# A change to a kernel

A Trainium2 kernel in raw Bass. Each change is traced through the code before it is run; then its result is given, and at the end why.

## The inputs

From the reference program:

~~~python
kernel_name = 'mk_gnn_preln_d4_gnn_r32_cd4fd2'
~~~

The reference program's inputs, by name, type and shape:

~~~text
x: float32 [3125, 64]
src: int32 [53125]
dst: int32 [53125]
edge_attr_64: float32 [53125, 64]
edge_weight: float32 [53125]
L1_gnn_W: float32 [64, 64]
L1_gnn_b: float32 [64]
L2_gnn_W_self: float32 [64, 64]
L2_gnn_W_neigh: float32 [64, 64]
L3_gnn_msg_W1: float32 [192, 128]
L3_gnn_msg_b1: float32 [128]
L3_gnn_msg_W2: float32 [128, 64]
L3_gnn_msg_b2: float32 [64]
L3_gnn_node_W1: float32 [128, 128]
L3_gnn_node_b1: float32 [128]
L3_gnn_node_W2: float32 [128, 64]
L3_gnn_node_b2: float32 [64]
L3_gnn_ln_scale: float32 [64]
L3_gnn_ln_offset: float32 [64]
~~~

## The kernel

This version passes the check below. Parts that the changes do not touch are left out, as marked.

~~~python
from contextlib import ExitStack
import concourse.bass as bass
from concourse import mybir
F32 = mybir.dt.float32
F16 = mybir.dt.float16
BF16 = mybir.dt.bfloat16
I32 = mybir.dt.int32
ALU = mybir.AluOpType
ACT = mybir.ActivationFunctionType
AX = mybir.AxisListType
N = 3125
E = 53125
D = 64
HID = 128
P = 128
# ... lines 16 to 18 left out
T = -(-E // P)
# ... lines 20 to 24 left out
ROUNDS = -(-NC // 4)
# ... lines 26 to 32 left out
PAIRS = T // 2
PW = 20
PC = NC * PW
PS = 8
# ... lines 37 to 39 left out
ITB = PAIRS // PS
# ... lines 41 to 45 left out
TK = T + KC
# ... lines 47 to 51 left out
HIGH = -(-N // SPAN)
# ... lines 53 to 65 left out
NB = (T - IT1 * Q * G) // (2 * PS)
T1 = IT1 * Q * G
SC = PS * PW
SS = 16
KEYS = 3224
SUMS1 = Q * IT1 + PS * NB
# ... lines 72 to 92 left out
assert len(SUM_AT) == Q * IT1 and max(SUM_AT) < NB * Q
# ... lines 94 to 107 left out
assert {c for b in EARLY_AT for c in EARLY_AT[b] if b <= NB - 4} == {*range(READY[0]), *range(SIDE, SIDE + READY[1])}
assert max(EARLY_AT) == NB - 3 and (NB - 1) % 2 == 1
assert PAIRS == PS * ITB and AW % 2 == 0 and AW >= WIDE and THR >= NC
# ... lines 111 to 113 left out
def general_path(nc, sem, base_row, x, src, dst, edge_attr, edge_weight, w1, b1, w2s, w2n, mw1, mb1, mw2, mb2,
                 nw1, nb1, nw2, nb2, ln_scale, ln_offset, out):
    with ExitStack() as ctx:
        def sb(name, shape, dt=F32):
            return ctx.enter_context(nc.sbuf_tensor(name, shape, dt))
        table = nc.dram_tensor("general_table", [N, D], F32, kind="Internal").ap()
        pr_table = nc.dram_tensor("general_pr_table", [N + W, HID], F32, kind="Internal").ap()
        drel_flat = nc.dram_tensor("general_drel_flat", [T * P], F32, kind="Internal").ap()
# ... lines 122 to 185 left out
        ld_edges, ld_x, ld_w = sem("ld_edges"), sem("ld_x"), sem("ld_w")
        fills = sem("fills")
# ... lines 188 to 211 left out
        ev = sem
        def on_sync(sp):
            sp.dma_start(xs[:, :, :], x.rearrange("(p c) d -> p c d", c=NC)).then_inc(ld_x, 16)
# ... lines 215 to 227 left out
            for a, b in loads:
                sp.dma_start(a, b).then_inc(ld_w, 16)
# ... lines 230 to 232 left out
            sp.wait_ge(fills, 7)
# ... lines 234 to 241 left out
            def l3_loads(it, q, base, edges):
                sp.wait_ge(seg_done[q], 1 + PASS_L3 * IT + it)
                if edges == G * P:
                    sp.dma_start(X[:, q, :, D:2 * D],
                                 edge_attr[bass.ds(base * P, G * P), :].rearrange("(j e) d -> e j d", e=P)).then_inc(edges_loaded[q], 16)
# ... lines 247 to 253 left out
                sp.dma_start(drel_bc[:, q, :], drel_flat[bass.ds(base * P, G * P)].partition_broadcast(P)).then_inc(drel_loaded[q], 16)
                _, nodes = nc.values_load_multi_w_load_instructions(
                    base_row[0:1, bass.ds(base, G)], engines=[sp.engine], min_val=0, max_val=N - 1,
                    skip_runtime_bounds_check_because="dst holds node numbers")
                for j in range(G):
                    sp.dma_start(prw[:, q, j, :], pr_table[bass.ds(nodes[j], W), :]).then_inc(prw_loaded[q], 16)
            with sp.Fori(0, IT - 1) as it:
# ... lines 261 to 267 left out
        def on_gpsimd(pool):
# ... lines 269 to 275 left out
            pool.affine_select(out=ident[:, :], in_=ident[:, :], compare_op=ALU.not_equal, fill=1.0,
                               base=0, pattern=[[-1, P]], channel_multiplier=1).then_inc(fills, 1)
            pool.tensor_copy(iota_row[:, :], iota_i[:, :]).then_inc(fills, 1)
            pool.tensor_copy(iota_p[:, :], iota_ip[:, :]).then_inc(fills, 1)
            pool.memset(ones_row[:, :], 1.0).then_inc(fills, 1)
            pool.memset(neg_half[:, :], -0.5).then_inc(fills, 1)
            pool.memset(ow[:, :, :, :], 1.0).then_inc(fills, 1)
            pool.memset(X[:, :, :, :], 0.0).then_inc(fills, 1)
# ... lines 284 to 286 left out
            def gathers(g):
                pool.wait_ge(table_stored, 16 * (g + 1))
                with pool.Fori(0, IT) as it:
                    for q in range(Q):
                        pool.wait_ge(idx_ready[q], g * IT + it + 1)
                        pool.wait_ge(seg_done[q], 1 + (g + 1) * IT + it)
                        pool.sem_inc(gathers_begun, 1)
# ... lines 294 to 297 left out
            pool.wait_ge(fills, 7)
# ... lines 299 to 316 left out
        def on_scalar(act):
            for free in x_t_ready + hid_ready + msg_ready:
                act.sem_inc(free, 1)
            def copy_idx(n, g, it, q):
                act.wait_ge(seg_done[q], 1 + n)
                nc.scalar.copy(idx[:, q, :], src_i[:, bass.ds(it * (Q * G) + q * G, G)]).then_inc(idx_ready[q], 1)
            act.wait_ge(ev("edge_cols"), 3)
            act.wait_ge(fills, 7)
            with act.Fori(0, IT) as it:
                for q in range(Q):
                    act.wait_ge(seg_done[q], 1 + it)
                    nc.scalar.copy(ow[:, q, :, 1], wcol[:, bass.ds(it * (Q * G) + q * G, G)]).then_inc(ev(f"ow_ready{q}"), 1)
            for g in range(5):
                with act.Fori(0, IT) as it:
# ... lines 331 to 342 left out
            act.sem_inc(ev("pr_ready"), 1)
            with act.Fori(0, IT) as it:
# ... lines 345 to 373 left out
        def on_tensor(pe):
            for free in seg_done + hid_done + msg_done:
                pe.sem_inc(free, 1)
            def edge_pass(n0, lhs, more=None):
                with pe.Fori(0, IT) as it:
# ... lines 379 to 406 left out
            pe.wait_ge(fills, 7)
# ... lines 408 to 413 left out
            pe.wait_ge(ld_w, 16 * 20)
# ... lines 415 to 429 left out
            turn_acc("sum_ps3")
            pe.wait_ge(ev("conv1_in"), 1)
# ... lines 432 to 462 left out
            with pe.Fori(0, IT) as it:
# ... lines 464 to 522 left out
        def on_vector(dve):
            dve.sem_inc(acc_step, Q * G)
# ... lines 525 to 551 left out
            def edge_pass(n, weighted=False, acc=acc_t, rows=D, l3=False):
                with dve.Fori(0, IT) as it:
                    for q in range(Q):
                        base = it * (Q * G) + q * G
                        dve.wait_ge(seg_done[q], 1 + n * IT + it)
                        for j in range(G):
                            t = base + j
                            if weighted:
                                op = dve.tensor_scalar(onehot[:, q, j, :], iota_row[:, :], drel[:, bass.ds(t, 1)], wcol[:, bass.ds(t, 1)],
                                                       ALU.is_equal, ALU.mult)
                            else:
                                op = dve.tensor_scalar(onehot[:, q, j, :], iota_row[:, :], drel[:, bass.ds(t, 1)], None, ALU.is_equal)
# ... lines 564 to 567 left out
                    for q in range(Q):
                        base = it * (Q * G) + q * G
                        bank = q % 2 if l3 else q
                        _, nodes = nc.values_load_multi_w_load_instructions(
                            base_row[0:1, bass.ds(base, G)], engines=[dve.engine], min_val=0, max_val=N - 1,
                            skip_runtime_bounds_check_because="dst holds node numbers")
                        dve.wait_ge(seg_done[q], 1 + n * IT + it + 1)
                        for j in range(G):
                            dve.wait_ge(acc_step, Q * G + n * T + base + j)
                            window = acc[:, bass.ds(nodes[j], W)]
# ... lines 578 to 590 left out
            dve.wait_ge(ld_x, 16)
            dve.wait_ge(fills, 7)
# ... lines 593 to 613 left out
            for g in range(3):
                clear_acc()
                dve.sem_inc(table_ready, 1)
# ... lines 617 to 628 left out
            dve.sem_inc(table_ready, 1)
            edge_pass(PASS_L1, weighted=True)
            dve.wait_ge(ev("sum_ps3"), 1)
            dve.wait_ge(table_stored, 16 * 4)
            dve.tensor_tensor(cur[:, :, :], cur[:, :, :], big_nodes, ALU.add).then_inc(ev("conv1_in"), 1)
# ... lines 634 to 645 left out
            dve.sem_inc(table_ready, 1)
            dve.sem_inc(ev("h_L2"), 1)
# ... lines 648 to 659 left out
            dve.sem_inc(table_ready, 1)
            dve.sem_inc(ev("h_L3"), 1)
            edge_pass(PASS_L3, l3=True)
            dve.wait_ge(ev("y1_used"), ROUNDS)
            link(dve.tensor_tensor(total[:, :, :], big_nodes, per_feature(nb2_bc), ALU.add))
            normalize(cur[:, :, :], total[:, :, :])
            link(dve.tensor_tensor(cur[:, :, :], cur[:, :, :], per_feature(scale_bc), ALU.mult))
            link(dve.tensor_tensor(cur[:, :, :], cur[:, :, :], per_feature(offset_bc), ALU.add))
            link(dve.tensor_tensor(hs[:, :, :], hs[:, :, :], cur[:, :, :], ALU.add))
            dve.tensor_tensor(xs[:, :, :], xs[:, :, :], hs[:, :, :], ALU.add).then_inc(ev("out_ready"), 1)
        return {'sync': on_sync, 'gpsimd': on_gpsimd, 'scalar': on_scalar, 'tensor': on_tensor, 'vector': on_vector}
def dense_path(nc, sem, base_row, pair_row, x, src, dst, edge_attr, edge_weight, w1, b1, w2s, w2n, mw1, mb1, mw2, mb2,
               nw1, nb1, nw2, nb2, ln_scale, ln_offset, out):
    with ExitStack() as ctx:
        def sb(name, shape, dt=F32):
            return ctx.enter_context(nc.sbuf_tensor(name, shape, dt))
        table = nc.dram_tensor("table", [NPAD, D], F32, kind="Internal").ap()
# ... lines 677 to 682 stand in the diff
        carved = {"prep": 0, "l3": 0}
        def carve(phase, n):
            at = carved[phase]
            carved[phase] = at + n
            assert at + n <= NC * AW // 2
            return a_words[:, at:at + n]
        raw_dst, raw_src, raw_w = (carve("prep", 4 * P) for _ in range(3))
        group_base, pair_base, next_base = (carve("prep", 4).bitcast(I32) for _ in range(3))
        assert carved["prep"] <= EARLY
        raw_dst, raw_src = raw_dst.bitcast(I32), raw_src.bitcast(I32)
        src_lo, src_hi = (carve("prep", 4 * P).bitcast(I32) for _ in range(2))
        drel_t, src_t, dst_t, key_r_t, key_l_t, key_b_t, key_rest = (carve("prep", 4 * P) for _ in range(7))
        src_low = carve("prep", 4 * P).bitcast(I32)
        drel_16, low_16 = (carve("prep", 2 * P).bitcast(F16) for _ in range(2))
# ... lines 697 to 707 left out
        iota_8 = sb("iota_8", [P, P, 8], F16)
        iota_r = sb("iota_r", [P, PC], F16)
        chunk_start = sb("chunk_start", [P, NC])
        ones = sb("ones", [P, 1])
        odd = sb("odd", [P, 1], I32)
# ... lines 713 to 732 left out
        small = pair[:, 3 * TK:NC * D].bitcast(F16)
        key_b = small[:, 0:PAIRS]
        xs_h = xs[:, 0:NC - 1, :].rearrange("p c d -> p (c d)").bitcast(F16)
# ... lines 736 to 755 left out
        acc_h = acc_mem[:, :].bitcast(F16)
        hot_l_at = 8 * PC
        keys_at = hot_l_at + 2 * 8 * P
        hot_l = [m.rearrange("p (v k) -> p v k", k=8) for m in
# ... lines 760 to 762 left out
        key_l = acc_h[:, 2 * (KEYS + TK):2 * (KEYS + TK) + T]
        assert keys_at // 2 + THR <= KEYS and N + GW <= NPAD <= KEYS and RP <= P
        half = NC * 2 * D
        x_parts = [m.bitcast(F16)[:, 0:half].rearrange("p (s k d) -> p s k d", k=2, d=D)
                   for m in (acc_mem[:, 0:half // 2], pair[:, 0:half // 2])]
        sums_t = acc_mem[:, half // 2:half // 2 + 2 * 4 * P].rearrange("p (r e) -> p r e", r=2)
        acc_t = acc_mem[0:D, :]
        h_t = acc_mem[D:2 * D, 0:NPAD]
        cur_h = cur[:, :, :].rearrange("p c d -> p (c d)").bitcast(F16)
# ... lines 772 to 786 left out
        drel_bc = carve("l3", Q * G * P // 2)[0:RP, :].bitcast(F16).rearrange("p (q e) -> p q e", q=Q)
# ... lines 788 to 794 left out
        h_parts = carve("l3", NC * D).bitcast(F16).rearrange("p (k c f) -> p k c f", k=2, f=D)
        keys = carve("l3", NM * P // 2).bitcast(F16).rearrange("p (u e) -> p u e", u=NM)
        hot_low = carve("l3", NM * 2 * P).bitcast(F16).rearrange("p (u m e) -> p u m e", u=NM, m=4)
        chunk_of = carve("l3", NM * (HIGH + 1)).rearrange("p (u s) -> p u s", u=NM)[:, :, 0:HIGH]
        picked = carve("l3", HIGH * D).rearrange("p (s f) -> p s f", f=D)
# ... lines 800 to 813 left out
        early_parts = [m.rearrange("p (s k d) -> p s k d", k=2, d=D) for m in
                       (iota_8[:, :, :].rearrange("p a k -> p (a k)"), acc_mem[:, KEYS:KEYS + 8 * D].bitcast(F16))]
        late_parts = cur_h[:, 0:len(LATE_CHUNKS) * 2 * D].rearrange("p (s k d) -> p s k d", k=2, d=D)
        turn2_at = len(LATE_CHUNKS) * D
        turn2_ring = cur[:, :, :].rearrange("p c d -> p (c d)")[:, turn2_at:turn2_at + 2 * 4 * P].rearrange("p (r e) -> p r e", r=2)
        assert turn2_at + 2 * 4 * P <= NC * D and KEYS + 8 * D <= (8 * PC + 2 * 8 * P + 4 * TK) // 2
        def part3(s):
            if s in LATE_CHUNKS:
                return late_parts[:, LATE_CHUNKS.index(s), :, :]
            return early_parts[s >= SIDE][:, s - SIDE * (s >= SIDE), :, :]
        def spare(n):
            return wcol[:, 0:n * D].rearrange("p (c d) -> p c d", d=D)
        spilled_words = a_words[:, SS * AW // 2:]
        spill = nc.dram_tensor("spilled_adjacency", [P, NC - SS, AW], F16, kind="Internal").ap()
        place = [0]
        def carve1(n):
            at = place[0]
            place[0] = at + n
# ... lines 832 to 842 stand in the diff
        seg = ctx.enter_context(nc.psum_tensor("seg", [P, 4, 512], F32))
        big_nodes = big[:, :, :].rearrange("p a b -> p (a b)")[:, 0:NC * D].rearrange("p (c d) -> p c d", d=D)
        banks = [big[:, b, :] for b in range(4)] + [seg[:, b, :] for b in range(4)]
        ld_edges, ld_x, ld_w, ld_l3 = sem("dense_ld_edges"), sem("dense_ld_x"), sem("dense_ld_w"), sem("ld_l3")
        fills = sem("dense_fills")
        pads = sem("dense_pads")
        drel_stored = sem("drel_stored")
        lanes_ready, hot_r_ready = sem("lanes_ready"), sem("hot_r_ready")
# ... lines 851 to 856 stand in the diff
        edges_loaded = [sem(f"edges_loaded{q}") for q in range(Q)]
        drel_loaded = [sem(f"drel_loaded{q}") for q in range(Q)]
        prw_loaded = [sem(f"prw_loaded{q}") for q in range(Q)]
        onehot_t_ready = [sem(f"onehot_t_ready{q}") for q in range(Q)]
        transposed = [sem(f"transposed{r}") for r in range(2)]
        x_t_ready = [sem(f"x_t_ready{r}") for r in range(2)]
        hid_done = [sem(f"hid_done{r}") for r in range(2)]
        hid_ready = [sem(f"hid_ready{r}") for r in range(2)]
        msg_done = [sem(f"msg_done{r}") for r in range(2)]
        msg_ready = [sem(f"msg_ready{r}") for r in range(2)]
        acc_step = sem("acc_step")
        dve_chain = sem("dve_chain")
        pool_chain = sem("pool_chain")
        table_ready, table_stored = sem("table_ready"), sem("table_stored")
        tail_loaded = sem("tail_loaded")
        ev = sem
# ... lines 873 to 889 left out
        def load_nodes(eng, row, at, n, top):
            _, v = nc.values_load_multi_w_load_instructions(
                row[0:1, bass.ds(at, n)], engines=[eng.engine], min_val=0, max_val=top,
# ... lines 893 to 899 left out
        def tile_widths(dve):
            dve.tensor_scalar(odd[:, :], iota_43[:, :], 1, None, ALU.bitwise_and).then_inc(ev("widths_ready"), 1)
            dve.wait_ge(ev("widths_ready"), 1)
            dve.tensor_scalar(shift[:, :], odd[:, :], float(SHIFT), None, ALU.mult).then_inc(ev("widths_ready"), 1)
            dve.tensor_scalar(width[:, :], odd[:, :], float(SECOND - FIRST), float(FIRST), ALU.mult, ALU.add).then_inc(ev("widths_ready"), 1)
        def load_edges(sp):
# ... lines 906 to 913 left out
            sp.dma_start(xs[:, 0:NC - 1, :], x[0:(NC - 1) * P, :].rearrange("(c p) d -> p c d", p=P)).then_inc(ld_x, 16)
            sp.wait_ge(ev("x_padded"), 1)
            sp.dma_start(xs[0:LASTN, NC - 1, :], x[(NC - 1) * P:N, :]).then_inc(ld_x, 16)
            for a, b in ((w1_sb[0:D, :], w1), (w1_sb[D:2 * D, :], w1), (w2_cat[:, 0:D], w2n), (w2_cat[:, D:2 * D], w2s),
                         (b1_bc[:, :], b1.partition_broadcast(P))):
                sp.dma_start(a, b).then_inc(ld_w, 16)
        def early_done(eng):
            eng.wait_ge(ld_edges, 13 * 16)
            eng.wait_ge(bases_loaded, 8 * 16)
            eng.wait_ge(ld_x, 32)
            eng.wait_ge(ld_w, 16 * 5)
            eng.wait_ge(fills, FILLS)
        def load_bases(act):
            act.wait_ge(pads, 4)
            for c in range(4):
                tiles = min(P, T - c * P)
                act.dma_start(pair_base[0:tiles, c:c + 1],
                              bass.AP(dst.tensor, c * P * P, [[2 * P, tiles // 2], [0, 2], [1, 1]]),
                              allow_slow_non_contiguous=True).then_inc(bases_loaded, 16)
                after = min(P, T - 1 - c * P)
                act.dma_start(next_base[0:after, c:c + 1],
                              bass.AP(dst.tensor, (c * P + 1) * P, [[P, after], [1, 1]]),
                              allow_slow_non_contiguous=True).then_inc(bases_loaded, 16)
            load_rows(act, raw_w, edge_weight)
            act.wait_ge(fills, FILLS - 1)
            nc.scalar.copy(st_d[:, 0:1], ones[:, :]).then_inc(fills, 1)
        def on_sync(sp):
            for many, rows, flat in ((1, drel_16, drel_flat), (2, low_16, low_flat)):
                sp.wait_ge(ev("rows_16_ready"), many)
# ... lines 943 to 956 stand in the diff
            sp.wait_ge(ev("parts_ready"), len(PIECES) + 2 * ROUNDS + 3)
            sp.wait_ge(table_ready, 3)
            sp.dma_start(table_nodes[:, HALVES[0], :], hs[:, HALVES[0], :]).then_inc(table_stored, 16)
            sp.wait_ge(ev("adjacency_over"), 1)
            sp.dma_start(mw1_r, mw1[D:2 * D, :]).then_inc(ev("mw1_r_loaded"), 16)
            for a, b in ((mw1_se[0:D, :], mw1[0:D, :]), (mw1_se[D:2 * D, :], mw1[2 * D:3 * D, :]),
                         (mb1_sb, mb1.rearrange("(p a) -> p a", a=1)), (mw2_sb, mw2),
                         (nw1_ah[0:D, :], nw1[D:2 * D, :]), (nw1_ah[D:2 * D, :], nw1[0:D, :]),
                         (nb1_sb, nb1.rearrange("(p a) -> p a", a=1)), (nw2_sb, nw2),
                         (nb2_bc, nb2.partition_broadcast(P)),
                         (scale_bc, ln_scale.partition_broadcast(P)), (offset_bc, ln_offset.partition_broadcast(P)),
                         *((mb2_sb[r * D:(r + 1) * D, :], mb2.rearrange("(p a) -> p a", a=1)) for r in range(2))):
                sp.dma_start(a, b).then_inc(ld_l3, 16)
            sp.wait_ge(table_ready, 4)
            sp.dma_start(table_nodes[:, HALVES[1], :], hs[:, HALVES[1], :]).then_inc(table_stored, 16)
            def load_keys(m, tile, u):
                sp.wait_ge(senders_ready, m + 1)
                sp.dma_start(keys[:, u, :], low_flat[bass.ds(tile * P, P)].partition_broadcast(P)).then_inc(keys_loaded[u], 16)
# ... lines 975 to 978 left out
            def edge_loads(it, q, base, edges):
                sp.wait_ge(hid_done[q % 2], 1 + 2 * it + q // 2)
                if edges == G * P:
                    sp.dma_start(X[:, q, :, D:2 * D],
                                 edge_attr[bass.ds(base * P, G * P), :].rearrange("(j e) d -> e j d", e=P)).then_inc(edges_loaded[q], 16)
# ... lines 984 to 990 left out
                sp.dma_start(drel_bc[:, q, :], drel_flat[bass.ds(base * P, G * P)].partition_broadcast(RP)).then_inc(drel_loaded[q], 16)
            def node_loads(q, base):
                node = load_nodes(sp, base_row, base, 1, N - 1)[0]
                sp.dma_start(prw[:, q, :], pr_table[bass.ds(node, GW), :].rearrange("r (k h) -> (r k) h", k=3)).then_inc(prw_loaded[q], 16)
            sp.wait_ge(drel_stored, 64)
            sp.wait_ge(ev("x_cleared"), 1)
# ... lines 997 to 1007 left out
            with sp.Fori(1, IT - 1) as it:
# ... lines 1009 to 1025 left out
        def pad_edges(pool):
# ... lines 1027 to 1035 left out
            pool.affine_select(out=ident[:, :], in_=ident[:, :], compare_op=ALU.not_equal, fill=1.0,
                               base=0, pattern=[[-1, P]], channel_multiplier=1).then_inc(fills, 1)
            for tile, pattern, per_partition in (
                    (starts, [[SUB, THR]], 0), (iota_p[:, :], [[1, 1]], 1), (iota_8[:, :, :], [[1, P], [0, 8]], 0),
                    (iota_43[:, :], [[1, 1]], 43), (iota_r[:, :], [[1, PC]], 0), (chunk_start[:, :], [[P, NC]], 0)):
                pool.iota(tile, pattern, base=0, channel_multiplier=per_partition,
                          allow_small_or_imprecise_dtypes=True).then_inc(fills, 1)
            pool.memset(ones[:, :], 1.0).then_inc(fills, 1)
            pool.memset(hot_l[1], 0.0).then_inc(fills, 1)
        def on_gpsimd(pool):
# ... lines 1046 to 1093 left out
            pool.sem_inc(ev("w_parts_ready"), 1)
# ... lines 1095 to 1097 left out
            def chunk_distance(c):
                firsts = load_nodes(pool, first_row, c * SUBS, SUBS, T)
                pool.wait_ge(hot_d_ready, c)
                for u in range(SUBS):
                    pool.tensor_tensor(rel[:, u * KS:(u + 1) * KS], dst_c[:, bass.ds(firsts[u], KS)],
                                       chunk_start[:, bass.ds(c, 1)].broadcast_to([P, KS]), ALU.subtract).then_inc(ev("rel_ready"), 1)
                pool.wait_ge(hot_d_used, c)
                for u in range(SUBS):
                    pool.tensor_copy(w_near[:, u * KS:(u + 1) * KS, :], w_parts[:, bass.ds(firsts[u], KS), :]).then_inc(ev("w_near_ready"), 1)
            chunk_distance(0)
            with pool.Fori(1, NC) as c:
# ... lines 1109 to 1118 left out
            pool.memset(X[:, Q - 1, :, :], 0.0).then_inc(ev("x_cleared"), 1)
            pool.iota(iota_4, [[P, 4]], base=0, channel_multiplier=1, allow_small_or_imprecise_dtypes=True).then_inc(ev("chooser_ready"), 1)
            pool.wait_ge(ev("x_cleared"), 1)
# ... lines 1122 to 1124 left out
        def steps(eng, stages, between=lambda s: None):
            longest = max(lag for lag, _ in stages)
# ... lines 1127 to 1133 left out
            with eng.Fori(peeled, IT) as it:
# ... lines 1135 to 1141 left out
        def on_scalar(act):
            for free in x_t_ready + hid_ready + msg_ready:
                act.sem_inc(free, 1)
            act.sem_inc(window_kept, 4)
# ... lines 1146 to 1148 left out
            nc.scalar.copy(drel_16, drel_t).then_inc(ev("rows_16_ready"), 1)
# ... lines 1150 to 1152 left out
            act.wait_ge(ev("src_low_ready"), 1)
            nc.scalar.copy(low_16, src_low).then_inc(ev("rows_16_ready"), 1)
# ... lines 1155 to 1160 left out
            nc.scalar.activation(cur[:, :, :], total, ACT.Square).then_inc(ev("squares0"), 1)
            act.wait_ge(ev("edges_cleared"), 1)
            def keep_windows(it, degrees):
                bases = load_nodes(act, pair_row, it * PS, PS, N - 1)
                for k in range(PS):
                    act.wait_ge(window_built, it * PS + (PS + 1 + k))
                    act.wait_ge(window_kept, it * PS + (k + 4))
                    nc.scalar.copy(A[:, :, bass.ds(bases[k], PW)],
                                   big[:, k % 4, 0:PC].rearrange("p (s d) -> p s d", d=PW)).then_inc(window_kept, 1)
                    if degrees and k == PS - 2:
                        act.wait_ge(hot_d_used, it)
                        nc.scalar.copy(deg[:, bass.ds(it - 1, 1), :], seg[:, 0:1, 0:4]).then_inc(ev("deg_kept"), 1)
            keep_windows(0, False)
            with act.Fori(1, ITB) as it:
# ... lines 1175 to 1181 left out
                    act.wait_ge(ev("turn2_used"), place - 1)
                nc.scalar.copy(turn2_ring[:, place % 2, 0:n], banks[TURN_BANK][:, 0:n]).then_inc(ev("h_t_L2"), 1)
            def copy_sums(n):
                for k in range(ROUNDS):
                    cols = min(4 * P, WIDE - 4 * k * P)
                    act.wait_ge(ev("sums_ps"), n * ROUNDS + k + 1)
                    if n * ROUNDS + k >= 2:
                        act.wait_ge(ev("sums_nodes"), n * ROUNDS + k - 1)
                    nc.scalar.activation(sums_t[:, k % 2, 0:cols], seg[:, 2 + k % 2, 0:cols], ACT.Copy,
                                         scale=1.0 / SCALE).then_inc(ev("sums_t"), 1)
            def copy_sums2(place):
                cols = min(4 * P, WIDE - 4 * ROUND_OF[place] * P)
                act.wait_ge(ev("sums_ps"), 3 * ROUNDS + place + 1)
                act.wait_ge(ev("sums_nodes"), 3 * ROUNDS + place - 1)
                nc.scalar.activation(sums_t[:, place % 2, 0:cols], banks[SUM_BANKS[place]][:, 0:cols], ACT.Copy,
                                     scale=1.0 / SCALE).then_inc(ev("sums_t"), 1)
            for n in range(3):
                copy_sums(n)
            for k in range(ROUNDS):
                n = min(4, NC - 4 * k) * P
                act.wait_ge(ev("conv1_ps"), k + 1)
                nc.scalar.copy(acc_t[:, 4 * k * P:4 * k * P + n], seg[0:D, k % 2, 0:n]).then_inc(ev("conv1_t"), 1)
            def keep_block(b, buf, more):
                if b >= 2:
                    act.wait_ge(ev("applied"), b - 1)
                for k in range(PS):
                    act.wait_ge(window_built, b * PS + (ITB * PS + PS + 1 + k))
                    nc.scalar.copy(stage1[:, buf, :, k * PW:(k + 1) * PW],
                                   big[:, k % 4, 0:PC].rearrange("p (s d) -> p s d", d=PW)).then_inc(window_kept, 1)
                    if k % 2:
                        more(b, k // 2)
            def weigh_rows(it, q):
# ... lines 1214 to 1222 left out
            for b in range(NB):
# ... lines 1224 to 1284 left out
        def on_tensor(pe):
            for free in seg_done + hid_done + msg_done:
                pe.sem_inc(free, 1)
            for free in hid_done:
                pe.sem_inc(free, 1)
            pe.sem_inc(rows_made, NM)
            pe.sem_inc(window_built, PS)
            for free in transposed:
                pe.sem_inc(free, 2)
            pe.wait_ge(fills, FILLS)
# ... lines 1295 to 1312 left out
            pe.wait_ge(ld_w, 16 * 5)
# ... lines 1314 to 1324 left out
            def windows(it, degrees, odd, first=False):
                for k in range(PS):
                    h = 2 * odd + k // 4
                    if k % 4 == 0:
                        pe.wait_ge(lanes_ready, it * 2 + (k // 4 + 1))
                    pe.wait_ge(hot_r_ready, it * PS + (k + 1))
                    pe.wait_ge(window_kept, it * PS + (k + 1))
                    for j, (low, high) in enumerate(SUBWIN):
                        op = nc.tensor.matmul(pair_window(k)[:, :, low:high], hot_l[h][:, :, (2 * k + j) % 8],
                                              pair_hots(k % 4 if first else k, j),
                                              start=(j == 0), stop=True, skip_group_check=(j == 1))
                    if k or not first:
                        last = (4 * odd * 4 + 2 * k - 1) % 32
                        op = nc.tensor.matmul(pair_window(k)[:, :, 0], hot_l[last // 8][:, :, last % 8],
# ... lines 1339 to 1351 left out
            with pe.Fori(1, ITB // 2) as two:
                windows(two * 2, True, 0)
                windows(two * 2 + 1, True, 1)
# ... lines 1355 to 1375 left out
            def dense_sums(n):
# ... lines 1377 to 1383 left out
                for k in range(ROUNDS):
# ... lines 1385 to 1394 left out
                    op.then_inc(ev("sums_ps"), 1)
# ... lines 1396 to 1410 left out
            pe.wait_ge(ev("conv1_in"), 1)
# ... lines 1412 to 1419 left out
            def weigh_pairs(b, q):
                it = b + ITB
                for k in (2 * q, 2 * q + 1):
                    h = k // 4
                    if k % 4 == 0:
                        pe.wait_ge(lanes_ready, it * 2 + (h + 1))
                    pe.wait_ge(hot_r_ready, it * PS + (k + 1))
                    pe.wait_ge(window_kept, it * PS + (k + 1))
                    for j, (low, high) in enumerate(SUBWIN):
                        for m in range(2):
                            op = nc.tensor.matmul(pair_window(k)[:, :, low:high], hot_l1[:, h, m, :, (2 * k + j) % 8],
# ... lines 1431 to 1440 left out
            def apply_block(b, buf, q, early):
                if q == 0:
                    pe.wait_ge(window_kept, (b + ITB) * PS + (PS + 4))
# ... lines 1444 to 1463 left out
            for b in range(NB):
# ... lines 1465 to 1470 left out
            for q in range(Q):
                apply_block(NB - 1, (NB - 1) % 2, q, False)
# ... lines 1473 to 1487 left out
            for place in range(ROUNDS):
# ... lines 1489 to 1522 left out
                op.then_inc(ev("sums_ps"), 1)
# ... lines 1524 to 1528 left out
            for half, ks in enumerate((range(0, 3), range(3, ROUNDS))):
                pe.wait_ge(ev("h_L3"), half + 1)
# ... lines 1531 to 1563 left out
            def node_hidden(it, q):
# ... lines 1565 to 1568 left out
                pe.wait_ge(ev("node_weights_ready"), 1)
                nc.tensor.matmul(made[:, 0:P], nw1_ah, acc_mem[:, bass.ds(it * P - NODES_LAG * P, P)],
# ... lines 1571 to 1631 left out
        def on_vector(dve):
            dve.sem_inc(acc_step, Q)
            dve.sem_inc(senders_ready, NM)
            dve.sem_inc(rows_chosen, 1)
# ... lines 1636 to 1642 left out
            def invsqrt(root=st_b[:, :], square=st_a[:, :], step=st_d[:, :]):
# ... lines 1644 to 1646 left out
                for _ in range(3):
# ... lines 1648 to 1664 left out
            def plain_hots(it, q):
                if q % 2 == 0:
                    return
                dve.wait_ge(seg_done[q], it + (1 + IT1))
                dve.tensor_tensor(onehot3[:, q - 1:q + 1, :, :].rearrange("p q j w -> p (q j) w"),
                                  iota_r[:, 0:GW].rearrange("p (a w) -> p a w", a=1).broadcast_to([P, 2 * G, GW]),
                                  drel[:, bass.ds(it * (Q * G) + (q - 1) * G, 2 * G)].rearrange("p (j a) -> p j a", a=1).broadcast_to([P, 2 * G, GW]),
                                  ALU.is_equal).then_inc(onehot_ready[q], 1)
            def add_window(n, sums, it, q, steps_done, last=None):
                node = load_nodes(dve, base_row, it * (Q * G) + q * G, 1, N - 1)[0]
                dve.wait_ge(seg_done[q if last is None else last], it + (2 + n * IT1))
                dve.wait_ge(acc_step, steps_done)
                window = (acc_mem, acc_t)[n][:, bass.ds(node, GW)]
                dve.tensor_tensor(window, window, sums, ALU.add).then_inc(acc_step, 1)
            def weighted_lanes(b, h):
# ... lines 1680 to 1689 stand in the diff
                it = b + ITB
                for k in (2 * q, 2 * q + 1):
                    dve.wait_ge(window_built, it * PS + (k + 5))
                    for j, (low, high) in enumerate(SUBWIN):
                        t = b * (2 * PS) + (T1 + 2 * k + j)
                        wide = NC * (high - low)
                        op = dve.tensor_scalar(hot_r1[:, 2 * (k % 4) + j, 0:wide], iota_r[:, 0:wide], key_r[:, bass.ds(t, 1)],
                                               scale1[:, bass.ds(t, 1)], ALU.is_equal, ALU.mult)
                    op.then_inc(hot_r_ready, 1)
            def add_pairs(b, buf, half, steps_done):
                nodes = load_nodes(dve, pair_row, b * PS + (T1 // 2 + 4 * half), 4, N - 1)
                dve.wait_ge(ev("applied"), b + 1)
                for i in range(4):
                    k = 4 * half + i
                    dve.wait_ge(acc_step, steps_done + i)
                    window = acc_mem[:, bass.ds(nodes[i], PW)]
                    dve.tensor_tensor(window, window, seg[:, 2 + buf, k * PW:(k + 1) * PW], ALU.add).then_inc(acc_step, 1)
            def early_nodes(b, buf):
# ... lines 1708 to 1710 left out
                def part(v):
                    return v[:, bass.ds(first, n, apart)]
# ... lines 1713 to 1717 left out
                nodes = xs[:, bass.ds(first, n, apart), :]
# ... lines 1719 to 1728 left out
            def block_step(b, q):
                step, buf = b * Q + q, b % 2
                if b < NB and q % 2 == 0:
                    weighted_lanes(b, q // 2)
                if b < NB:
# ... lines 1734 to 1755 left out
            def node_of(v, it):
                return v[:, bass.ds(it - NODES_LAG, 1), :]
            def one_node(v):
                return v.rearrange("p (a d) -> p a d", a=1)
            def node_step(it, j, op):
                op.then_inc(ev("node_steps"), 1)
                dve.wait_ge(ev("node_steps"), it * NODE_STEPS + (j - NODES_LAG * NODE_STEPS))
            def node_norm(it, q):
# ... lines 1764 to 1766 left out
                node_step(it, 3, dve.tensor_reduce(st_c[:, bass.ds(it - NODES_LAG, 1)], squares, AX.X, ALU.add))
# ... lines 1768 to 1770 left out
            def choose_rows(it, q):
# ... lines 1772 to 1776 left out
                dve.tensor_scalar(chunk_of[:, u, :], iota_r[:, 0:HIGH], src_high[:, bass.ds(t, 1)], None, ALU.is_equal).then_inc(ev("chunk_found"), 1)
                dve.wait_ge(ev("chunk_found"), m + 1)
                dve.wait_ge(rows_made, m + (NM + 1))
                dve.tensor_tensor(picked, made.rearrange("p (s f) -> p s f", f=D),
                                  chunk_of[:, u, :].rearrange("p (s a) -> p s a", a=1).broadcast_to([P, HIGH, D]), ALU.mult).then_inc(ev("picked"), 1)
                dve.wait_ge(ev("picked"), m + 1)
                dve.wait_ge(transposed[q % 2], 1 + 2 * it + q // 2)
                op = dve.tensor_reduce(X[:, q, 2, 0:D], picked.rearrange("p s f -> p f s"), AX.X, ALU.add)
                if nodes_done(it, q, 1):
                    op = node_step(it, 1, dve.tensor_tensor(node_of(nb, it), node_rows.rearrange("p (a d) -> p a d", a=1), one_node(nb2_bc), ALU.add))
                    dve.sem_inc(rows_chosen, 1)
# ... lines 1788 to 1807 left out
            dve.wait_ge(fills, FILLS)
# ... lines 1809 to 1821 left out
            dve.tensor_scalar(src_low, raw_src, SPAN - 1, None, ALU.bitwise_and).then_inc(ev("src_low_ready"), 1)
# ... lines 1823 to 1826 left out
            dve.wait_ge(ld_x, 32)
# ... lines 1828 to 1830 left out
            dve.tensor_copy(key_r, banks[1][:, 0:TK])
            dve.tensor_copy(key_l, banks[2][:, 0:T])
            dve.memset(key_b[:, 0:1], NO_KEY)
            dve.tensor_copy(key_b[:, 1:PAIRS], banks[3][:, 1:T - 1].rearrange("p (q two) -> p q two", two=2)[:, :, 0])
            link(dve.tensor_copy(dst_c, banks[0][:, 0:TK]))
            dve.sem_inc(ev("keys_ready"), 1)
            dve.wait_ge(ev("counts_ps"), 1)
            link(dve.tensor_scalar(first_row[:, :], banks[7][0:1, P:P + THR], 1.0, 0.0, ALU.subtract, ALU.max))
            dve.sem_inc(ev("ranges_ready"), 1)
            def same_as(out_, keys, lanes, wide):
                return dve.tensor_tensor(out_, keys.rearrange("p (a k) -> p a k", a=1).broadcast_to([P, lanes, wide]),
                                         iota_8[:, 0:lanes, 0:wide], ALU.is_equal)
            def window_hots(it, degrees, odd, turn):
                for half in range(2):
# ... lines 1845 to 1850 stand in the diff
                        if turn >= 2:
                            dve.wait_ge(window_built, it * PS + (k + 1))
                        elif (turn == 0) == (k >= 4):
                            dve.wait_ge(window_built, it * PS + (k + 5))
                        for j, (low, high) in enumerate(SUBWIN):
                            at, wide = NC * FIRST * j, NC * (high - low)
                            op = dve.tensor_scalar(hot_r[k % 4 if turn == 0 else k][:, at:at + wide], iota_r[:, 0:wide],
                                                   key_r[:, bass.ds(it * (2 * PS) + 2 * k + j, 1)], None, ALU.is_equal)
                        op.then_inc(hot_r_ready, 1)
                        if degrees and k == 2:
                            dve.wait_ge(ev("rel_ready"), it * SUBS)
                            dve.wait_ge(hot_d_used, it - 1)
                            dve.tensor_tensor(hot_d, rel.rearrange("p (a k) -> p a k", a=1).broadcast_to([P, SUB, KD]),
                                              iota_d.rearrange("p v u k -> p v (u k)"), ALU.is_equal).then_inc(hot_d_ready, 1)
            window_hots(0, False, 0, 0)
            dve.wait_ge(ev("squares0"), 1)
            link(dve.tensor_reduce(st_c[:, :], cur[:, :, :], AX.X, ALU.add))
            dve.sem_inc(ev("variances0"), 1)
            dve.wait_ge(ev("centred0"), 1)
            window_hots(1, True, 1, 1)
            with dve.Fori(1, ITB // 2) as two:
                window_hots(two * 2, True, 0, 2)
                window_hots(two * 2 + 1, True, 1, 2)
# ... lines 1874 to 1886 left out
            for cols in PIECES:
                link(dve.scalar_tensor_tensor(cur[:, cols, :], total[:, cols, :], 0.0, per_node(st_b)[:, cols, :], ALU.max, ALU.mult))
                split_features(x_parts[0][:, cols, 0, :], x_parts[0][:, cols, 1, :], cur[:, cols, :])
                dve.sem_inc(ev("parts_ready"), 1)
            link(dve.memset(x_parts[1][LAST_ROWS:P, NC - 1, :, :], 0.0))
            link(dve.scalar_tensor_tensor(total, total, 0.0, per_node(st_a), ALU.max, ALU.mult))
            dve.wait_ge(ld_x, 48)
# ... lines 1894 to 1909 left out
            for n in range(3):
                for k in range(ROUNDS):
# ... lines 1912 to 1917 left out
                    dve.sem_inc(ev("sums_read"), 1)
                    if n:
                        link(dve.tensor_tensor(total[rows, cols, :], total[rows, cols, :], sums, ALU.add))
                    if n < 2:
# ... lines 1922 to 1924 left out
                        dve.sem_inc(ev("parts_ready"), 1)
# ... lines 1926 to 1929 left out
            variances(slice(0, NC))
            invsqrt()
            link(dve.tensor_tensor(st_b[:, :], st_b[:, :], dinv1[:, :], ALU.mult))
            for cols in HALVES:
                dve.scalar_tensor_tensor(cur[:, cols, :], cur[:, cols, :], 0.0, per_node(st_b)[:, cols, :],
                                         ALU.max, ALU.mult).then_inc(table_ready, 1)
            dve.wait_ge(table_ready, 2)
            dve.sem_inc(ev("conv1_in"), 1)
            dve.wait_ge(ev("spilled"), 16)
            dve.wait_ge(ev("sums_ps"), 3 * ROUNDS)
            weights = wcol[:, 0:T].bitcast(I32)
            dve.tensor_scalar(scale1.bitcast(I32), weights, -(1 << 23), None, ALU.bitwise_and)
            link(dve.tensor_scalar(mantissa.bitcast(I32), weights, (1 << 23) - 1, 137 << 23, ALU.bitwise_and, ALU.bitwise_or))
# ... lines 1943 to 1948 stand in the diff
            def scaled(cols):
                link(dve.scalar_tensor_tensor(hs[:, cols, :], hs[:, cols, :], 0.0, per_node(st_b)[:, cols, :], ALU.max, ALU.mult))
            def split3(cols, parts):
                split_features(parts[:, :, 0, :], parts[:, :, 1, :], hs[:, cols, :])
            sides = [(slice(at, at + READY[i]), early_parts[i][:, 0:READY[i], :, :]) for i, at in enumerate((0, SIDE))]
            for q in range(Q):
                block_step(0, q)
            dve.wait_ge(ev("conv1_t"), ROUNDS)
            dve.wait_ge(ev("lower_cleared"), 1)
            for b in range(1, NB):
                for q in range(Q):
                    block_step(b, q)
                if b == NB - 2:
                    roots1()
                    for cols, _ in sides:
                        link(dve.tensor_tensor(hs[:, cols, :], xs[:, cols, :], per_node(mean1)[:, cols, :], ALU.subtract))
                        scaled(cols)
            for q in range(Q):
                block_step(NB, q)
            for cols, parts in sides:
                split3(cols, parts)
                dve.sem_inc(ev("parts_ready"), 1)
            for half in range(2):
                add_pairs(NB - 1, (NB - 1) % 2, half, Q + SUMS1 - PS + 4 * half)
# ... lines 1973 to 2001 left out
            dve.sem_inc(ev("parts_ready"), 1)
            scaled(slice(SIDE + READY[1], NC))
            split3(slice(SIDE + READY[1], NC), late_parts[:, SIDE - 8:len(LATE_CHUNKS), :, :])
            dve.sem_inc(ev("parts_ready"), 1)
            link(dve.memset(nb[:, NC - 1, :], 0.0))
            def neighbours(place):
# ... lines 2008 to 2013 left out
                dve.sem_inc(ev("nb_ready"), 1)
# ... lines 2015 to 2020 left out
            def scale_rows(part):
# ... lines 2022 to 2027 left out
                dve.sem_inc(ev("h_L3"), 1)
# ... lines 2029 to 2042 left out
            dve.sem_inc(ev("adjacency_over"), 1)
# ... lines 2044 to 2047 left out
            dve.sem_inc(ev("h_parts_ready"), 1)
# ... lines 2049 to 2059 left out
            dve.sem_inc(ev("pr_ready"), 1)
# ... lines 2061 to 2083 left out
            dve.sem_inc(ev("node_weights_ready"), 1)
            steps(dve, [(1, receivers), (5, message), (0, senders), (4, plain_hots), (0, node_norm),
                        (7, add_windows),
                        (0, choose_rows)],
                  between)
            scaled_out(0)
            cols = OUTS[1]
            dve.wait_ge(ev("y1_used"), 1)
            link(dve.tensor_tensor(nb[:, cols, :], big[:, 0, 0:4 * D].rearrange("p (c d) -> p c d", d=D), last_nodes(nb2_bc), ALU.add))
            link(dve.tensor_tensor(cur[:, cols, :], nb[:, cols, :], nb[:, cols, :], ALU.mult))
            link(dve.tensor_reduce(st_c[:, cols], cur[:, cols, :], AX.X, ALU.add))
            link(dve.tensor_tensor(nb[:, cols, :], nb[:, cols, :], last_nodes(scale_bc), ALU.mult))
            last_norm(1)
            scaled_out(1)
        return {'chunk_start': chunk_start, 'tile_widths': tile_widths, 'load_edges': load_edges, 'load_bases': load_bases, 'pad_edges': pad_edges, 'early_done': early_done, 'sync': on_sync, 'gpsimd': on_gpsimd, 'scalar': on_scalar, 'tensor': on_tensor, 'vector': on_vector}
# ... lines 2099 to 2105 stand in the diff
        sems = {}
        def sem(name):
            if name not in sems:
                sems[name] = ctx.enter_context(nc.semaphore(name))
            return sems[name]
        base_row = ctx.enter_context(nc.sbuf_tensor("base_row", [1, T + G], I32))
        pair_row = ctx.enter_context(nc.sbuf_tensor("pair_row", [1, PAIRS], I32))
        crowded = ctx.enter_context(nc.sbuf_tensor("crowded", [1, 1], I32))
        base_loaded, base_steps, crowded_ready = sem("base_loaded"), sem("base_steps"), sem("crowded_ready")
        with nc.sbuf_tensor("early_loads", [P, EARLY], F32), \
                nc.sbuf_tensor("tile_block", [1, T], I32) as tile_block, nc.sbuf_tensor("same", [1, 4, T], F32) as same:
            pass
        general = general_path(nc, lambda name: sem(SHARED.get(name, name)), base_row[:, :], *args)
        dense = dense_path(nc, sem, base_row[:, :], pair_row[:, :], *args)
        block = ctx.enter_context(nc.Block())
        def crowded_value(eng):
            eng.wait_ge(crowded_ready, 1)
            _, v = nc.values_load_multi_w_load_instructions(
# ... lines 2124 to 2127 left out
        def _(sp):
# ... lines 2129 to 2138 left out
        def _(pool):
# ... lines 2140 to 2156 left out
        def _(act):
# ... lines 2158 to 2164 left out
        def _(pe):
# ... lines 2166 to 2171 left out
        def _(dve):
# ... lines 2173 to 2188 left out
            dve.tensor_scalar(same[:, 0, T - 1:T], base_row[:, T1 - G:T1 - G + 1], PW - 0.5 - (SIDE * P - GW), None, ALU.add).then_inc(base_steps, 1)
# ... lines 2190 to 2204 left out
def kernel(**inputs):
# ... lines 2206 to 2211 left out
    for name in _INS:
        a = _np.ascontiguousarray(inputs[name])
        arrays[f"in_{name}_dram"] = a
        args.append(nc.dram_tensor(f"in_{name}_dram", a.shape, _mybir.dt.from_np(a.dtype), kind="ExternalInput").ap())
    for i, (shape, dtype) in enumerate(_OUTS):
        dt = _mybir.dt.from_np(_np.dtype(dtype))
        args.append(nc.dram_tensor(f"out_{i}_dram", shape, dt, kind="ExternalOutput").ap())
# ... lines 2219 to 2222 left out
~~~

## The check

Each version is built for the chip and then run in the instruction-level simulator with its race detector on. The run must end, and the outputs must be finite and agree with the reference within bounds. A version can fail by a data race, a semaphore race, a deadlock, NaN or inf, wrong values, a read of memory that it has not written, or a refusal by the build. The simulator fills memory that was never written with NaN and refuses most reads of bytes that still belong to an earlier tile.

## Change 1, to the kernel above

~~~diff
--- before.py
+++ after.py
@@ -677,6 +677,7 @@
         pr_table = nc.dram_tensor("pr_table", [NPAD, 3 * HID], BF16, kind="Internal").ap()
         table_nodes = table.rearrange("(c p) d -> p c d", p=P)
         drel_flat = nc.dram_tensor("drel_flat", [T * P], F16, kind="Internal").ap()
+        lanes_kept = nc.dram_tensor("lanes_kept", [2 * ITB, P, 8 * P], F16, kind="Internal").ap()
         low_flat = nc.dram_tensor("low_flat", [T * P], F16, kind="Internal").ap()
         A = sb("A", [P, NC, AW], F16)
         a_words = A[:, :, :].rearrange("p s d -> p (s d)").bitcast(F32)
@@ -832,11 +833,11 @@
             assert at + n <= (NC - SS) * AW // 2
             return spilled_words[:, at:at + n]
         stage1 = carve1(2 * NC * SC).rearrange("p (b s c) -> p b s c", b=2, s=NC)
-        lanes1 = carve1(4 * P).bitcast(F16).rearrange("p (v k) -> p v k", k=8)
+        lanes1 = [carve1(4 * P).bitcast(F16) for _ in range(2)]
         hot_l1 = carve1(2 * 2 * 4 * P).bitcast(F16).rearrange("p (h m v k) -> p h m v k", h=2, m=2, k=8)
         hot_r1 = carve1(8 * PC // 2).bitcast(BF16).rearrange("p (t c) -> p t c", t=8)
         scale1 = carve1(T)
-        mantissa = carve1(T)
+        mantissa = lanes1[1].bitcast(F32)[:, 0:T]
         mantissa_hi, mantissa_lo = (carve1(T // 2).bitcast(F16) for _ in range(2))
         scratch = a_words[:, NC * AW // 2 - NC * D:NC * AW // 2].rearrange("p (c d) -> p c d", d=D)
         big = ctx.enter_context(nc.psum_tensor("big", [P, 4, 512], F32))
@@ -851,6 +852,7 @@
         window_built, window_kept = sem("window_built"), sem("window_kept")
         hot_d_ready, hot_d_used = sem("hot_d_ready"), sem("hot_d_used")
         bases_loaded = sem("bases_loaded")
+        lanes_stored, lanes_loaded = sem("lanes_stored"), [sem(f"lanes_loaded{half}") for half in range(2)]
         gathered = [sem(f"gathered{q}") for q in range(Q)]
         onehot_ready = [sem(f"onehot_ready{q}") for q in range(Q)]
         seg_done = [sem(f"seg_done{q}") for q in range(Q)]
@@ -943,14 +945,36 @@
                 rows = rows.rearrange("p (c e) -> p c e", e=P)
                 sp.dma_start(flat[0:3 * P * P].rearrange("(c p e) -> p c e", p=P, e=P), rows[:, 0:3, :]).then_inc(drel_stored, 16)
                 sp.dma_start(flat[3 * P * P:T * P].rearrange("(p e) -> p e", e=P), rows[0:T - 3 * P, 3, :]).then_inc(drel_stored, 16)
+            def store_lanes(it, odd):
+                for half in range(2):
+                    sp.wait_ge(lanes_ready, it * 2 + (half + 1))
+                    sp.dma_start(lanes_kept[bass.ds(it * 2 + half, 1), :, :].rearrange("a p e -> p (a e)"),
+                                 hot_l[2 * odd + half].rearrange("p v k -> p (v k)")).then_inc(lanes_stored, 16)
+            store_lanes(0, 0)
+            store_lanes(1, 1)
+            with sp.Fori(1, ITB // 2) as two:
+                store_lanes(two * 2, 0)
+                store_lanes(two * 2 + 1, 1)
+            def load_lanes(b, half):
+                if b:
+                    sp.wait_ge(lanes_ready, (b + ITB) * 2 + (half - 1))
+                sp.dma_start(lanes1[half], lanes_kept[T1 // 8 + 2 * b + half, :, :]).then_inc(lanes_loaded[half], 16)
             sp.wait_ge(window_kept, PAIRS + 4)
             sp.dma_start(xs[:, 0:NC - 1, :], x[0:(NC - 1) * P, :].rearrange("(c p) d -> p c d", p=P)).then_inc(ld_x, 16)
             sp.dma_start(spill, A[:, SS:NC, :]).then_inc(ev("spilled"), 16)
             for k, cols in enumerate(HALVES):
                 sp.wait_ge(table_ready, k + 1)
                 sp.dma_start(table_nodes[:, cols, :], cur[:, cols, :]).then_inc(table_stored, 16)
+            sp.wait_ge(ev("spilled"), 16)
+            sp.wait_ge(ev("sums_ps"), 3 * ROUNDS)
+            sp.wait_ge(lanes_stored, 2 * ITB * 16)
+            load_lanes(0, 0)
+            sp.wait_ge(ev("weights_split"), 1)
+            load_lanes(0, 1)
+            for b in range(1, NB):
+                for half in range(2):
+                    load_lanes(b, half)
             sp.wait_ge(ev("applied"), NB)
-            sp.wait_ge(ev("spilled"), 16)
             for k in ROUND_OF:
                 cols = slice(4 * k * P, min(4 * (k + 1) * P, WIDE))
                 sp.dma_start(A[:, SS:NC, cols], spill[:, :, cols]).then_inc(ev(f"reloaded{k}"), 16)
@@ -1680,10 +1704,9 @@
                 it = b + ITB
                 tiles = bass.ds(b * (2 * PS) + (T1 + 8 * h), 8)
                 dve.wait_ge(window_built, it * PS + (5 + 4 * h))
-                same_as(lanes1, key_l[:, tiles], P, 8).then_inc(ev("lanes_plain"), 1)
-                dve.wait_ge(ev("lanes_plain"), b * 2 + (h + 1))
+                dve.wait_ge(lanes_loaded[h], (b + 1) * 16)
                 for m, part in enumerate((mantissa_hi, mantissa_lo)):
-                    op = dve.tensor_tensor(hot_l1[:, h, m, :, :], lanes1,
+                    op = dve.tensor_tensor(hot_l1[:, h, m, :, :], lanes1[h].rearrange("p (v k) -> p v k", k=8),
                                            part[:, tiles].rearrange("p (a k) -> p a k", a=1).broadcast_to([P, P, 8]), ALU.mult)
                 op.then_inc(lanes_ready, 1)
             def weighted_hots(b, q):
@@ -1845,6 +1868,7 @@
                     h = 2 * odd + half
                     if turn >= 2:
                         dve.wait_ge(window_built, it * PS + (4 * half - 3))
+                        dve.wait_ge(lanes_stored, it * 32 + (16 * half - 48))
                     same_as(hot_l[h], key_l[:, bass.ds(it * (2 * PS) + 8 * half, 8)], P, 8)
                     same_as(hot_b[h], key_b[:, bass.ds(it * PS + 4 * half, 4)], NC, 4).then_inc(lanes_ready, 1)
                     for k in range(4 * half, 4 * half + 4):
@@ -1943,6 +1967,7 @@
             link(dve.tensor_scalar(scale1, scale1, 1.0 / 1024, None, ALU.mult))
             link(dve.tensor_copy(mantissa_hi, mantissa))
             link(dve.tensor_tensor(mantissa_lo, mantissa, mantissa_hi, ALU.subtract))
+            dve.sem_inc(ev("weights_split"), 1)
             def roots1():
                 link(dve.tensor_scalar(st_a[:, :], st_c[:, :], 1.0 / D, EPS, ALU.mult, ALU.add))
                 invsqrt()
@@ -2099,7 +2124,8 @@
 SHARED = {"ld_edges": "rows_weighed", "sum_ps2": "early_steps", "ow_ready0": "pr_high", "ow_ready1": "pr_middle", "ow_ready2": "keys_loaded0", "ow_ready3": "keys_loaded1",
           "rstd_in": "senders_ready", "rstd_out": "rows_made", "self_out": "rows_chosen", "self_kept": "chunk_found",
           "neigh_out": "h_parts_ready", "acc_cleared": "rows2_read", "deg_ps": "chooser_ready", "pads": "sums_cleared",
-          "sum_ps0": "node_weights_ready", "sum_ps1": "node_steps", "ld_w": "picked", "fills": "rows_16_ready", "h_L2": "src_low_ready", "ld_x": "x_cleared", "sum_ps3": "squares0"}
+          "sum_ps0": "node_weights_ready", "sum_ps1": "node_steps", "ld_w": "picked", "fills": "rows_16_ready", "h_L2": "src_low_ready", "ld_x": "x_cleared", "sum_ps3": "squares0",
+          "idx_ready3": "lanes_plain", "conv1_in": "conv1_in", "h_L3": "weights_split", "idx_ready0": "lanes_stored", "idx_ready1": "lanes_loaded0", "idx_ready2": "lanes_loaded1"}
 def build(nc, *args):
     dst = args[2]
     with ExitStack() as ctx:
~~~

### Trace

1. Diff by hunk.
 - New DRAM tensor `lanes_kept` [2*ITB, P, 8P] F16.
 - `lanes1` becomes two [P, 1024] F16 buffers, and `mantissa` is carved out of `lanes1[1]`.
 - New semaphores `lanes_stored`, `lanes_loaded0`, `lanes_loaded1`.
 - SP gains `store_lanes` (reads `hot_l`) and `load_lanes` (writes `lanes1`), and the wait on `spilled` moves earlier.
 - `weighted_lanes` drops the `same_as` and the `lanes_plain` wait, and waits on `lanes_loaded[h]`.
 - `window_hots` gains a wait on `lanes_stored` for turn >= 2.
 - DVE increments `weights_split`.
 - `SHARED` gains general-path names.

2. Sizes. T = ceil(53125/128) = 416, PAIRS = 208, ITB = 26, so there are 52 slabs. NC = 25, PC = 500, SC = 160. The carve1 total in words is stage1 8000, lanes 1024, hot_l1 2048, hot_r1 2000, scale1 416 and mantissa parts 416, which is 13904. The limit is 9*AW/2. The definition of AW is not printed. With AW >= WIDE and WIDE near N or more, 3125 gives 14062, so it fits; the growth over the old layout is only 96 words. `mantissa` needs 416 of the 512 words of `lanes1[1]`. The shapes hold.

3. Slab index. Store `it*2+half` holds tiles it*16+8*half onward. The load for (b, half) reads T1/8+2b+half, which is tile T1+16b+8*half, equal to `tiles` in `weighted_lanes`. The DMA copies 1024 F16 per partition on both sides, with no cast. `scalar_tensor`-type legality does not arise, since the changed operand is still SBUF F16. The values match those the removed `same_as` produced.

4. Are the loads ordered against the memory they reuse? `load_lanes(0, 0)` comes after `spilled` 16 and `sums_ps` 3*ROUNDS, the two waits DVE itself uses before writing this region. It also follows `lanes_stored` 52*16, a full total, so all slabs have landed in DRAM. `load_lanes(0, 1)` waits for `weights_split`, which follows the linked `mantissa_lo` subtract, the last printed reader of `mantissa`. That overlay is covered.

5. Later loads. For b = 1, half = 0 the wait is (1+26)*2-1 = 53, which `weighted_lanes(0, 0)` raises after reading `lanes1[0]`. For half = 1 it is 54, raised by (0, 1). Each `lanes_loaded[half]` has one load in flight, and DVE waits (b+1)*16. These follow the one-semaphore-per-slot rule that the Trainium skill gives under DMA.

6. Can SP and DVE block each other? SP issues store 0 once `lanes_ready` is 1. DVE at it = 2, half = 0 wants `lanes_stored` 16, and SP needs only increments already made. The later SP waits (`sums_ps`, `weights_split`, `lanes_ready`) are raised by engines that do not need SP's subsequent work in the printed lines. No cycle appears.

7. Semaphore names. Previously idx_ready0..3, lanes_plain and h_L3 made six; now lanes_stored, lanes_loaded0/1, lanes_plain, h_L3 and weights_split make six. The count is unchanged. General and dense are alternative paths.

8. Does `dve.wait_ge(lanes_stored, it * 32 + (16 * half - 48))` prove the right store is done? At it = 2, half = 0 the threshold is 16 and `hot_l[0]` is about to be rewritten, so store 0 must be complete. Stores 0 to 3 may all be in flight, since SP waits only for `lanes_ready` 1..4 between them, and all raise one semaphore. The DMA page of the Trainium skill says two in-flight DMAs sharing a semaphore can fill the count before the earlier one lands, and that completion is not FIFO per issuing engine. Engine completions of stores 1 to 3 can therefore meet 16 while store 0 still reads `hot_l[0]`. In a middle trip, it = 10, half = 1, the threshold is 288, or 18 stores, with stores 17 to 20 possibly open: the same looseness.

9. What guards the last stores? The last DVE wait is at it = 25, half = 1: 800+16-48 = 768, i.e. 48 stores. Stores 48 to 51 read all four `hot_l` buffers, and the only later wait on `lanes_stored` is SP's 832, which sits after the table stores.

10. Who reuses those bytes? `hot_l_at = 8 * PC` = 4000 halves, and `keys_at = hot_l_at + 2 * 8 * P` leaves two buffers in `acc_h`, words 2000 to 3024 of `acc_mem`. `sums_t` is `acc_mem` words 1600 to 2624. ACT's `copy_sums(0)` writes it after `sums_ps` 1. That comes from PE and DVE; none of them waits on a store completion in any printed or added line. SP's `window_kept` wait orders only issue. Before the change, only PE read `hot_l` there, and `window_kept` followed it.

11. Could a later DMA on SP's queue stand in? DVE waits `ld_x` 48 for the xs load issued after the stores, but the first `parts_ready` increments precede that wait. PE's exact wait is left out. The overlap of `sums_t` with the outstanding read stays open.

12. Weighing. The arithmetic, overlay, loads and progress hold. Two ordering gaps remain: the shared counter for four in-flight stores, met first at it = 2, and the unguarded stores 48 and 49 against `sums_t`. Both amount to a DMA read of `hot_l` with an unordered overwrite. The forecast is a data race, with a semaphore-race report as the nearest alternative for the first gap. If DMA completions on one queue are credited as ordered, the first gap closes, and the second may too.

Verdict before the run: it fails with a data race (chance of passing: 32 in 100).

### Result

The version failed with a semaphore race.

~~~text
SemaphoreRace: DVE (I-16401) waits for semaphore $113 lanes_stored >= 16, which can be met by SP (I-470) (incremented it to 16) and also by SP (I-474) (incremented it to 48): on hardware the wait may pass after either.
~~~

## Trying a fix

Step 8 found it: stores I-470 and I-474 can both satisfy DVE I-16401's `lanes_stored >= 16`. The repair must order each store's increment after the previous ones. Waiting in `store_lanes` needs no extra semaphores. Steps 9 to 11's unguarded last four reads get waits too.

~~~diff
--- before.py
+++ after.py
@@ -949,4 +949,5 @@
                 for half in range(2):
                     sp.wait_ge(lanes_ready, it * 2 + (half + 1))
+                    sp.wait_ge(lanes_stored, it * 32 + 16 * half)
                     sp.dma_start(lanes_kept[bass.ds(it * 2 + half, 1), :, :].rearrange("a p e -> p (a e)"),
                                  hot_l[2 * odd + half].rearrange("p v k -> p (v k)")).then_inc(lanes_stored, 16)
@@ -961,4 +962,5 @@
                 sp.dma_start(lanes1[half], lanes_kept[T1 // 8 + 2 * b + half, :, :]).then_inc(lanes_loaded[half], 16)
             sp.wait_ge(window_kept, PAIRS + 4)
+            sp.wait_ge(lanes_stored, 2 * ITB * 16)
             sp.dma_start(xs[:, 0:NC - 1, :], x[0:(NC - 1) * P, :].rearrange("(c p) d -> p c d", p=P)).then_inc(ld_x, 16)
             sp.dma_start(spill, A[:, SS:NC, :]).then_inc(ev("spilled"), 16)
@@ -968,5 +970,4 @@
             sp.wait_ge(ev("spilled"), 16)
             sp.wait_ge(ev("sums_ps"), 3 * ROUNDS)
-            sp.wait_ge(lanes_stored, 2 * ITB * 16)
             load_lanes(0, 0)
             sp.wait_ge(ev("weights_split"), 1)
@@ -1896,4 +1897,5 @@
                 window_hots(two * 2, True, 0, 2)
                 window_hots(two * 2 + 1, True, 1, 2)
+            dve.wait_ge(lanes_stored, 2 * ITB * 16)
             dve.wait_ge(ev("deg_kept"), NC)
             def split_features(high, low, value):
~~~

With n = 2*it + half, store n starts only after count 16*n, so DVE's 16*(n - 3) is met only by stores 0 to n - 4. All 52 end at 832 before SP reloads `xs` and before DVE leaves the windows. No cycle appears, since the stores need only earlier `lanes_ready` counts. The space total and semaphore names stay. The remaining risk is a hidden conflict in left-out overlays or in the later `lanes1` loads. Chance of passing: 77 in 100.

The patched version passed the check.

The pass confirms exact `lanes_stored` thresholds; the patched version was not run on a chip. The fault is cured, with more order than needed. The try's "The repair must order each store's increment after the previous ones" is too strict: that holds only while all stores share one counter and DVE waits for an intermediate count of it. One counter per buffer would keep up to four stores in flight, an overlap now given up. No run tested the two 832 waits alone. The forecast's "the stores need only earlier `lanes_ready` counts" is false: each store now also waits for the stores before it.

## Why change 1 failed

A wait for a count may not be open to an increment that is ordered neither after the wait nor after the increments it counted. The Trainium skill's page "DMA: Bandwidth & Descriptors" gives the ground: DMAs in flight on one semaphore fill each other's count. Before the change only PE read `hot_l` here, and DVE's `window_built` wait held back the rewrite.

A chip can be harmed too (not run): `same_as(hot_l[h], ...)` could overwrite lanes still being read, leaving wrong slabs in `lanes_kept`.

The trace in hindsight. Step 8 reached the exact wait and threshold. Step 12 chose the wrong class: "The forecast is a data race, with a semaphore-race report as the nearest alternative for the first gap." The ambiguity stands at the wait itself, whatever `hot_l` accesses follow, so the nearer forecast was the semaphore race.

The second gap, of steps 9 to 11, was not reported, and no run shows whether it would have been. Step 10's "none of them waits on a store completion in any printed or added line" is too wide: DVE waits in `window_hots` for all but the last four stores. The patched version closes the gap on DVE's side with a wait for 832. SP's wait for 832 before the `xs` reload matters only if a `hot_l` buffer lies in `xs`, and the lines that place the four buffers are left out. ACT's `copy_sums` gets no wait of its own; it is likely ordered through DVE's `parts_ready` and PE's `sums_ps`, but PE's wait is left out.

To carry over. When several increments, such as those of DMAs in flight together, raise one semaphore, check each wait for an intermediate count. An increment that could meet the wait in place of one it counted, and that is ordered neither after the wait nor after the increments it counted, makes a semaphore race, even before any overlap of bytes is considered.
